# A change to a kernel

A Trainium2 kernel in raw Bass. Each change is traced through the code before it is run; then its result is given, and at the end why.

## The inputs

From the reference program:

~~~python
kernel_name = 'mk_adaln_d2_jaxref_r4_6d753e'
~~~

The reference program's inputs, by name, type and shape:

~~~text
L0_attn_X: float32 [2, 2048, 256]
L0_attn_W_q: float32 [256, 256]
L0_attn_W_k: float32 [256, 256]
L0_attn_W_v: float32 [256, 256]
L0_attn_W_o: float32 [256, 256]
L0_ffn_gate_w: float32 [8, 256]
L0_ffn_expert_w: float32 [8, 256, 256]
L0_c: float32 [2, 256]
L0_wmod: float32 [256, 1536]
L1_attn_key: float32 [512, 4, 256]
L1_attn_value: float32 [512, 4, 256]
L1_attn_u_w: float32 [512, 256]
L1_attn_u_b: float32 [512]
L1_attn_v_w: float32 [512, 256]
L1_attn_v_b: float32 [512]
L1_attn_o_w: float32 [256, 512]
L1_attn_o_b: float32 [256]
L1_attn_pos: float32 [8, 511]
L1_attn_zero: float32 [8, 1]
L1_attn_neg: float32 [8, 511]
L1_ffn_ln_w: float32 [256]
L1_ffn_Wg: float32 [256, 8]
L1_ffn_bg: float32 [8]
L1_ffn_W1a: float32 [8, 256, 1024]
L1_ffn_b1a: float32 [8, 1024]
L1_ffn_W1b: float32 [8, 256, 1024]
L1_ffn_b1b: float32 [8, 1024]
L1_ffn_W2: float32 [8, 1024, 256]
L1_ffn_b2: float32 [8, 256]
L1_c: float32 [2, 256]
L1_wmod: float32 [256, 1536]
~~~

## The kernel

This version passes the check below. Parts that the changes do not touch are left out, as marked.

~~~python
from contextlib import ExitStack
import numpy as np
import concourse.bass as bass
from concourse import mybir
F32 = mybir.dt.float32
BF16 = mybir.dt.bfloat16
I32 = mybir.dt.int32
U32 = mybir.dt.uint32
F32R = mybir.dt.float32r
ACT = mybir.ActivationFunctionType
ALU = mybir.AluOpType
AX = mybir.AxisListType
B, T, D = 2, 2048, 256
NTOK = B * T
P = 128
KT = D // P
CH = 512
TPC = CH // P
NCH = NTOK // CH
CPS = T // CH
NT = NTOK // P
H0, DH = 16, 16
HG = 4
NS = B * H0 // HG
JT = T // P
VW = 32
SPLIT = 3
Q_PARTS = (0, 0, 1, 1, 0, 2)
K_PARTS = (0, 1, 0, 1, 2, 0)
QROWS = DH * len(Q_PARTS)
# ... lines 31 to 37 left out
ST = 512
SPT = ST // P
# ... lines 40 to 43 left out
SIZES = [ST, ST, HT, ST, ST, HT, ST, HT] * 3
NTILES = len(SIZES)
# ... lines 46 to 54 left out
class Count:
    def __init__(self, engine, sem, start=0):
        self.engine, self.sem, self.start, self.n = engine, sem, start, 0
# ... lines 58 to 60 left out
    def wait(self):
        self.engine.wait_ge(self.sem, self.start + self.n)
# ... lines 63 to 65 left out
def first(i):
    return isinstance(i, int) and i == 0
# ... lines 68 to 73 left out
    def sb(self, name, shape, dt=F32):
        return self.stack.enter_context(self.nc.sbuf_tensor(name, shape, dt))
    def ps(self, name, shape, dt=F32):
        return self.stack.enter_context(self.nc.psum_tensor(name, shape, dt))
    def sem(self, name):
        taken = self.nc.alloc_semaphore(name)
        Mem.of_stage.append(taken)
        return taken
SA, CA, GA, SB_, CB, GB = range(6)
def modulation(nc, a, k):
    with ExitStack() as stack:
# ... lines 85 to 92 left out
        loaded = k.constants_loaded
        c_ready, cb_ready, ones_set = m.sem("silu_c_ready"), m.sem("cb_ready"), m.sem("mod_ones_set")
        product, copied, own = m.sem("mod_product"), m.sem("mod_copied"), m.sem("mod_own")
        x_loaded = k.x_loaded
        LOADS = 6
        with nc.Block() as block:
# ... lines 99 to 104 left out
            def _(sp):
                sp.dma_start(cT[:, 0, :, :], a["cT0"]).then_inc(loaded, 16)
                sp.dma_start(cT[:, 1, :, :], a["cT1"]).then_inc(loaded, 16)
                for layer, name in enumerate(("wmod0", "wmod1")):
                    sp.dma_start(wm[:, layer, :, :], a[name].rearrange("(k p) n -> p k n", p=P)).then_inc(loaded, 16)
                sp.dma_start(k.ident[:, :], a["ident"]).then_inc(loaded, 16)
                sp.dma_start(masks[:, :], a["masks"]).then_inc(loaded, 16)
                sp.wait_ge(loaded, 16 * LOADS)
            @block.scalar
            def _(act):
                act.wait_ge(loaded, 16 * LOADS)
# ... lines 116 to 142 left out
            def _(dve):
                nc.vector.memset(ones[:, :], 1.0).then_inc(ones_set, 1)
                dve.wait_ge(ones_set, 1)
# ... lines 146 to 156 left out
                dve.wait_ge(loaded, 16 * LOADS)
                own_n = Count(dve, own)
# ... lines 159 to 164 left out
def guard_gates(nc, k, own, sign, mag):
    for mods in k.mods:
        for which in (GA, GB):
            gate = mods[:, :, which, :]
            own.wait()
            own.add(nc.vector.tensor_scalar(sign, gate, 0.0, 2.0, ALU.is_ge, ALU.mult))
            own.step(nc.vector.scalar_tensor_tensor(out=mag, in0=gate, scalar=-1.0, in1=gate,
                                                    op0=ALU.mult, op1=ALU.max))
            own.step(nc.vector.tensor_scalar(mag, mag, 0.25, None, ALU.max))
            own.step(nc.vector.scalar_tensor_tensor(out=gate, in0=sign, scalar=-1.0, in1=mag,
# ... lines 175 to 177 left out
def aggregate(nc, own, k):
    (mean_e, m2_e), (mean_o, m2_o) = ((k.stats[:, :, i], k.stats[:, :, i + 1]) for i in (1, 4))
    own.add(nc.vector.tensor_tensor(k.mean[:, :], mean_e, mean_o, ALU.add))
    own.add(nc.vector.tensor_tensor(k.spread[:, :], mean_e, mean_o, ALU.subtract))
    own.step(nc.vector.tensor_tensor(k.ve[:, :], m2_e, m2_o, ALU.add))
    own.add(nc.vector.tensor_scalar(k.mean[:, :], k.mean[:, :], 0.5, None, ALU.mult))
    own.add(nc.vector.tensor_scalar(k.ve[:, :], k.ve[:, :], 1.0 / D, EPS, ALU.mult, ALU.add))
    own.step(nc.vector.scalar_tensor_tensor(out=k.spread[:, :], in0=k.spread[:, :], scalar=0.25, in1=k.spread[:, :],
                                            op0=ALU.mult, op1=ALU.mult))
    assert own.n == AGGREGATE_STEPS
# ... lines 188 to 193 left out
def root(nc, pool, k, norm):
# ... lines 195 to 198 left out
    nc.gpsimd.tensor_tensor(k.rstd[:, :], k.ve[:, :], k.neghalf[:, :], ALU.pow).then_inc(k.rstd_ready, 1)
def normalize(nc, k, own, i, h, scale, shift, done):
    for u in range(TPC):
        own.add(nc.vector.tensor_scalar(h[:, u, :], k.x[:, at(i * TPC + u, 1, 1), :].rearrange("p o d -> p (o d)"),
                                        k.mean[:, at(i * TPC + u, 1, 1)], k.rstd[:, at(i * TPC + u, 1, 1)],
                                        ALU.subtract, ALU.mult))
# ... lines 205 to 212 stand in the diff
def load_values(engine, k, s, va, loaded):
    engine.dma_start(va, k.v_scr[s, :, :, :]).then_inc(loaded, 16)
def projections(nc, a, k):
    with ExitStack() as stack:
# ... lines 217 to 224 left out
        parts = m.sb("parts", [P, 2, SPLIT, KT, CH], BF16)
# ... lines 226 to 230 left out
        w_high, w_ready = m.sem("a_w_high"), m.sem("a_w_ready")
        h_ready, turned, hT_high, hT_ready = m.sem("a_h_ready"), m.sem("a_turned"), m.sem("a_hT_high"), m.sem("a_hT_ready")
        qk_psum, v_psum = m.sem("a_qk_psum"), m.sem("a_v_psum")
        qk_taken, rot_ready = m.sem("a_qk_taken"), m.sem("a_rot_ready")
# ... lines 235 to 241 stand in the diff
            chunk(0, 0)
            chunk(1, 1)
            with engine.Fori(1, NCH // 2 - 1) as i:
                chunk(2 * i, 0)
                chunk(2 * i + 1, 1)
            chunk(NCH - 2, 0)
            chunk(NCH - 1, 1)
        def last_chunk(i):
            return isinstance(i, int) and i == NCH - 1
        with nc.Block() as block:
            @block.sync
            def _(sp):
                def store(i):
# ... lines 255 to 257 left out
                    for hg in range(NHG):
                        sp.dma_start(
                            k.v_scr[at(b * NHG + hg, 1, 1), :, at(c, TPC, TPC), :].rearrange("s p u n -> (s p) u n"),
                            va[:, :, HG * hg:HG * hg + HG, :].rearrange("p u h n -> p u (h n)")).then_inc(va_stored, 16)
                    for qk in range(2):
                        sp.wait_ge(last_part, 2 * i + qk + 1)
                        for part in range(SPLIT):
                            sp.dma_start(
                                k.qk_scr[qk, part][at(b, D, D), at(c, CH, CH)].rearrange("(k p) t -> p k t", p=P),
                                parts[:, qk, part, :, :]).then_inc(parts_stored[qk], 16)
                sp.dma_start(raw[:, :, :], a["wqkv"].rearrange("(k p) n -> p k n", p=P)).then_inc(w_loaded, 16)
                sp.dma_start(trig[:, :, :], a["trig"]).then_inc(trig_loaded, 16)
                with sp.Fori(0, NCH) as i:
                    store(i)
                for qk in range(2):
                    sp.wait_ge(parts_stored[qk], 16 * SPLIT * NCH)
                sp.wait_ge(va_stored, 16 * NHG * NCH)
            @block.gpsimd
            def _(pool):
                def add(i, qk):
                    pool.wait_ge(qk_taken, 4 * i + 2 * qk + 2)
                    if not first(i):
                        pool.wait_ge(last_part, 2 * i + qk - 1)
                    nc.gpsimd.tensor_tensor(rem[:, qk, :, :], rot[:, qk, 0, :, :], rot[:, qk, 1, :, :],
                                            ALU.add).then_inc(rot_ready, 1)
                def split_off(i, qk):
                    pool.wait_ge(rounded, 4 * i + 2 * qk + 2)
                    nc.gpsimd.tensor_tensor(parts[:, qk, 2, :, :], rem[:, qk, :, :], parts[:, qk, 1, :, :],
                                            ALU.subtract).then_inc(last_part, 1)
                def chunk(i, par):
                    for qk in range(2):
# ... lines 289 to 294 stand in the diff
                                            ).then_inc(w_ready, 1)
                all_chunks(pool, chunk)
            @block.vector
            def _(dve):
                def norm(i):
                    c = Count(dve, own, AGGREGATE_STEPS + NORM_STEPS * i)
                    if not first(i):
# ... lines 302 to 308 left out
                def rotate(i, qk):
                    for s in range(2):
                        dve.wait_ge(qk_psum, 4 * i + 2 * qk + s + 1)
                        table = trig[:, s, at(i % CPS, CH, CH)]
                        nc.vector.tensor_tensor(rot[:, qk, s, :, :], p_qk[:, s, :, :],
                                                table.unsqueeze(1).to_broadcast([P, KT, CH]),
                                                ALU.mult).then_inc(qk_taken, 1)
                def split(i, qk):
                    dve.wait_ge(rounded, 4 * i + 2 * qk + 1)
                    nc.vector.tensor_tensor(rem[:, qk, :, :], rem[:, qk, :, :], parts[:, qk, 0, :, :],
                                            ALU.subtract).then_inc(rem_ready, 1)
                def chunk(i, par):
                    if not last_chunk(i):
                        norm(i + 1)
                    if first(i):
                        dve.wait_ge(trig_loaded, 16)
                    else:
                        split(i - 1, 1)
                    rotate(i, 0)
                    if not last_chunk(i):
                        rest_of_hT(i + 1, 1 - par)
                    split(i, 0)
                    rotate(i, 1)
                aggregate(nc, Count(dve, own), k).then_inc(k.ve_ready, 1)
                dve.wait_ge(k.rstd_ready, 1)
# ... lines 334 to 336 left out
                nc.vector.memset(va[:, :, :, :], 1.0).then_inc(ones_set, 1)
                all_chunks(dve, chunk)
                split(NCH - 1, 1)
            @block.scalar
            def _(act):
# ... lines 342 to 344 left out
                def take_v(i):
                    act.wait_ge(v_psum, i + 1)
                    if first(i):
                        act.wait_ge(ones_set, 1)
                    else:
                        act.wait_ge(va_stored, 16 * NHG * i)
                    nc.scalar.activation(va[:, :, :, 0:DH], p_v[:, :, :].rearrange("p u (h d) -> p u h d", d=DH),
                                         ACT.Copy).then_inc(va_ready, 1)
                def split(i, qk):
                    act.wait_ge(rot_ready, 2 * i + qk + 1)
                    if not first(i):
                        act.wait_ge(parts_stored[qk], 16 * SPLIT * i)
# ... lines 357 to 381 stand in the diff
                    pe.wait_ge(h_ready, i + 1)
                    if not first(i):
                        pe.wait_ge(hT_ready, i)
                    for kt in range(KT):
# ... lines 386 to 389 left out
                def product(i, par, qk):
                    for s in range(2):
                        if not (first(i) and qk == 0):
                            pe.wait_ge(qk_taken, 4 * i + 2 * qk + s - 1)
                        for mb in range(KT):
                            for kt in range(KT):
                                col = (2 * qk + s) * D + mb * P
# ... lines 397 to 401 left out
                def chunk(i, par):
                    pe.wait_ge(hT_ready, i + 1)
                    if first(i):
                        pe.wait_ge(w_ready, 3)
                    product(i, par, 0)
                    if not first(i):
                        pe.wait_ge(va_ready, i)
                    for u in range(TPC):
                        for kt in range(KT):
                            for wp, hp in PRODUCTS:
                                last = nc.tensor.matmul(p_v[:, u, :], hT[:, par, hp, kt, u * P:(u + 1) * P],
                                                        w[:, wp, kt, 4 * D:5 * D],
                                                        start=(kt, wp, hp) == (0, HI, HI),
                                                        stop=(kt, wp, hp) == (KT - 1, LO, HI))
                    last.then_inc(v_psum, 1)
                    if not last_chunk(i):
                        turn(i + 1)
                    product(i, par, 1)
                turn(0)
                all_chunks(pe, chunk)
UNITS = sum(TPC * (c + 1) for c in range(CPS))
NBUF = 3
def attention(nc, a, k):
    with ExitStack() as stack:
        m = Mem(nc, stack)
        NPROBS, NSCORES = 3, 3
        qa_rest = m.sb("qa", [P, NBUF - 1, HG, T], BF16)
        ka_rest = m.sb("ka", [P, NBUF - 1, HG, T], BF16)
        va_rest = m.sb("va3", [P, NBUF - 1, JT, HG * VW])
        qa = [k.qa0] + [qa_rest[:, n, :, :] for n in range(NBUF - 1)]
        ka = [k.ka0] + [ka_rest[:, n, :, :] for n in range(NBUF - 1)]
        va = [k.va0] + [va_rest[:, n, :, :] for n in range(NBUF - 1)]
# ... lines 434 to 437 left out
        max_parts = m.sb("max_parts", [P, TPC, SPLIT, HG], BF16)
        max_rows = m.sb("max_rows", [SPLIT * HG, 2, CH], BF16)
# ... lines 440 to 445 left out
        scores_ready, probs_ready, probs_used = m.sem("scores_ready"), m.sem("probs_ready"), m.sem("probs_used")
        diag_masked = m.sem("diag_masked")
# ... lines 448 to 451 left out
        ones_set, own, recip_ready = m.sem("ones_set"), m.sem("b_own"), m.sem("recip_ready")
# ... lines 453 to 462 left out
        diag_no = {}
# ... lines 464 to 494 left out
        def output_at(s, n):
            c, j = units[n]
            if j != AFTER_TURN_O or not c and first(s):
# ... lines 498 to 500 left out
        for n, (c, j) in enumerate(units):
            M_ORDER += [("max", u) for pair in range(2) for u in maxima_of(n, pair, True)]
            S_ORDER += [("exp", HG * n + h) for h in range(HG)]
            if n in TURN_MAXIMA:
                S_ORDER.append(("rows", CPS * TURN_MAXIMA[n][1] + TURN_MAXIMA[n][0]))
            if j == AFTER_TURN_O:
                M_ORDER.append(("out", c - 1))
        M_AT, S_AT = {x: i for i, x in enumerate(M_ORDER)}, {x: i for i, x in enumerate(S_ORDER)}
# ... lines 509 to 514 left out
        def wait_m_bank(pe, s, x, more):
            i = M_AT[x] - 2
            if i < 0:
                what, which = M_ORDER[i]
                which -= NMAX if what == "max" else CPS
                if first(s):
# ... lines 521 to 523 left out
            if first(s) and (what, which) == ("out", -1):
# ... lines 525 to 533 left out
        def wait_s_bank(pe, s, x, more):
            i = S_AT[x] - NSCORES
            if i < 0 and first(s):
# ... lines 537 to 539 left out
            if not more and S_ORDER[i][0] == "rows" and S_ORDER[i][1] >= CPS:
                i -= NSCORES
            what, which = S_ORDER[i]
            if what == "rows":
# ... lines 544 to 546 left out
        with nc.Block() as block:
            @block.gpsimd
            def _(pool):
                def load(s):
                    if s >= NBUF:
                        pool.wait_ge(probs_used, UNITS * (s - NBUF + 1))
                    load_scores_rows(pool, k, s, qa[s % NBUF], ka[s % NBUF], stage_loaded[s % NBUF])
                    load_values(pool, k, s, va[s % NBUF][:, :, :], stage_loaded[s % NBUF])
                def mask(s, n):
# ... lines 556 to 558 left out
                        pool.wait_ge(probs_ready, HG * (UNITS * s + n) + h + 1)
                        block_ = probs[:, (UNITS * s + n) % NPROBS, h, lo:lo + P]
                        last = nc.gpsimd.affine_select(block_, block_, pattern=[[1, P]], compare_op=ALU.is_ge, fill=0.0, base=0,
                                                       channel_multiplier=-1)
# ... lines 563 to 576 stand in the diff
                    n = CPS * s + c
                    sp.wait_ge(max_rows_ready, n + 1)
                    sp.dma_start(k.max_scr[c % 2], max_rows[:, c % 2, :]).then_inc(max_stored, 16)
                    sp.wait_ge(max_stored, 16 * n + 16)
                    if not first(n):
                        sp.wait_ge(max_placed, 16 * n)
                    sp.dma_start(qa[buf][QROWS:QROWS + SPLIT, :, c * CH:(c + 1) * CH],
                                 k.max_scr[c % 2].rearrange("(o h) t -> o h t", o=SPLIT)).then_inc(max_placed, 16)
                def stage(s, buf, more, loads):
                    for n in range(UNITS):
                        turned = maxima_turned_at(s, n, more)
                        if turned:
                            place(turned[0], (buf + TURN_MAXIMA[n][1]) % NBUF, turned[1])
# ... lines 590 to 593 left out
            def _(pe):
                def maximum(s, buf, u, at_bank):
                    c, i, bank, hp = max_units[u]
                    width = CH if bank < c else P * (i + 1)
                    for hh in range(2):
                        hd = 2 * hp + hh
                        q0 = (c * TPC + i) * P
                        last = nc.tensor.matmul(p_m[:, at_bank, hh, 0:width], qa[buf][0:QROWS, hd, q0:q0 + P],
                                                ka[buf][0:QROWS, hd, bank * CH:bank * CH + width],
# ... lines 603 to 607 left out
                def scores(s, buf, n, h, more):
# ... lines 609 to 612 left out
                    nc.tensor.matmul(p_s[:, s_bank(x, buf), lo:CH], ka[buf][0:QROWS + SPLIT, h, j * P:(j + 1) * P],
                                     qa[buf][0:QROWS + SPLIT, h, c * CH + lo:(c + 1) * CH],
                                     start=True, stop=True).then_inc(scores_ready, 1)
                def values(s, buf, n):
                    c, j = units[n]
                    lo = max(0, j - TPC * c) * P
                    if n in diag_no:
                        pe.wait_ge(diag_masked, DIAGS * s + diag_no[n] + 1)
                    else:
                        pe.wait_ge(probs_ready, HG * (UNITS * s + n) + HG)
                    if j == 0 and (c or not first(s)):
# ... lines 624 to 628 left out
                def turn_maxima(n, at_bank):
                    pe.wait_ge(max_parts_ready, n + 1)
                    rows = p_s[:, at_bank, :].bitcast(BF16)
                    for i in range(TPC):
                        last = nc.tensor.transpose(rows[0:SPLIT * HG, i * P:(i + 1) * P],
# ... lines 634 to 639 left out
                                                   k.ident[:, :])
                    last.then_inc(o_turned, 1)
                def stage(s, buf, more, loads):
                    nbuf = (buf + 1) % NBUF
# ... lines 644 to 649 stand in the diff
                            if pair:
                                if n:
                                    values(s, buf, n - 1)
                                elif not first(s):
                                    values(s - 1, (buf - 1) % NBUF, UNITS - 1)
# ... lines 655 to 663 left out
                        if turned:
                            x = ("rows", CPS * TURN_MAXIMA[n][1] + TURN_MAXIMA[n][0])
# ... lines 666 to 672 left out
                pe.wait_ge(k.stage0_loaded, 16 * LOADS)
                for u in range(2 * MAX_LEAD):
                    if u >= 2:
                        pe.wait_ge(max_taken, u - 1)
# ... lines 677 to 683 stand in the diff
                pe.wait_ge(max_taken, NMAX * NS)
                turn_outputs(NS - 1, CPS - 1, 0)
            @block.scalar
            def _(act):
                def exponentials(s, buf, n):
                    c, j = units[n]
                    lo = max(0, j - TPC * c) * P
                    if n >= NPROBS or not first(s):
# ... lines 692 to 700 left out
                def take_rows(n, c, at_bank):
                    act.wait_ge(max_turned, n + 1)
                    if not (isinstance(n, int) and n < 2):
                        act.wait_ge(max_stored, 16 * (n - 1))
                    nc.scalar.activation(max_rows[:, c % 2, :], p_s[:, at_bank, :].bitcast(BF16)[0:SPLIT * HG, 0:CH],
                                         ACT.Copy).then_inc(max_rows_ready, 1)
                def stage(s, buf, more, loads):
                    for n, (c, j) in enumerate(units):
# ... lines 709 to 711 left out
                        elif j == AFTER_O and not first(s):
                            take_o(s - 1, CPS - 1, UNITS - 1)
                        turned = maxima_turned_at(s, n, more)
                        if turned:
                            at_bank = s_bank(("rows", CPS * TURN_MAXIMA[n][1] + TURN_MAXIMA[n][0]), buf)
# ... lines 717 to 720 left out
                take_o(NS - 1, CPS - 1, UNITS - 1)
            @block.vector
            def _(dve):
                def take_max(s, u, at_bank):
# ... lines 725 to 727 left out
                    nc.vector.tensor_reduce(out=tile_max[:, 2 * hp:2 * hp + 2, i, bank], in_=p_m[:, at_bank, :, 0:width],
                                            op=ALU.max, axis=AX.X).then_inc(max_taken, 1)
                def split_max(s, c):
                    n = CPS * s + c
                    step = Count(dve, own, MAX_OWN * n)
                    dve.wait_ge(max_taken, NMAX * s + sum(ends_chunk(u) * (u + 1) for u in range(NMAX) if max_units[u][0] == c))
                    if not first(n):
                        dve.wait_ge(max_turned, n)
                    part = [max_parts[:, :, q, :].rearrange("p i h -> p h i") for q in range(SPLIT)]
                    step.step(nc.vector.tensor_reduce(out=row_max[:, :, :], in_=tile_max[:, :, :, 0:c + 1],
                                                      op=ALU.max, axis=AX.X))
# ... lines 739 to 773 left out
                dve.wait_ge(probs_used, UNITS * (NS - 2) + 1)
                guard_gates(nc, k, Count(dve, gates_own), sign, mag)
                divide(NS - 1, CPS - 1, 0)
def output_projection(nc, a, k):
    with ExitStack() as stack:
# ... lines 779 to 790 left out
        with nc.Block() as block:
            @block.sync
            def _(sp):
                def load(i, par):
                    sp.dma_start(xin[:, par, :, :],
                                 a["x"][at(i, CH, CH), :].rearrange("(u p) d -> p u d", p=P)).then_inc(x_loaded[par], 16)
# ... lines 797 to 804 left out
            def _(act):
                def chunk(i):
                    if not first(i):
                        act.wait_ge(turned, i)
                    nc.scalar.activation(still[:, :, :], k.x[:, at(i, TPC, TPC), :], ACT.Copy).then_inc(still_ready, 1)
                    act.wait_ge(turned, i + 1)
                    if not first(i):
                        act.wait_ge(product, i)
                    nc.scalar.activation(aT[:, :, :], p_t[:, :, :], ACT.Copy).then_inc(aT_ready, 1)
# ... lines 814 to 817 left out
            def _(pe):
                def chunk(i):
                    pe.wait_ge(still_ready, i + 1)
                    for kt in range(KT):
                        for u in range(TPC):
                            last = nc.tensor.transpose(p_t[:, kt, u * P:(u + 1) * P], still[:, u, kt * P:(kt + 1) * P],
                                                       k.ident[:, :])
                    last.then_inc(turned, 1)
                    pe.wait_ge(aT_ready, i + 1)
                    if not first(i):
                        pe.wait_ge(scaled, i)
                    for u in range(TPC):
                        for kt in range(KT):
                            last = nc.tensor.matmul(p_o[:, u, :], aT[:, kt, u * P:(u + 1) * P], w[:, kt, :],
                                                    start=kt == 0, stop=kt == KT - 1)
                    last.then_inc(product, 1)
# ... lines 834 to 851 left out
def top1_experts(nc, a, k):
# ... lines 853 to 855 left out
    with ExitStack() as stack:
# ... lines 857 to 863 left out
        top, top_at, same = m.sb("c_top", [P, 1]), m.sb("c_top_at", [P, 1]), m.sb("c_same", [P, E0])
# ... lines 865 to 870 left out
        loaded = m.sem("c_loaded")
# ... lines 872 to 877 left out
        own = m.sem("c_own")
# ... lines 879 to 889 left out
        with nc.Block() as block:
            @block.sync
            def _(sp):
                sp.dma_start(raw_gate[:, :, :], a["gateT"].rearrange("(k p) n -> p k n", p=P)).then_inc(loaded, 16)
                sp.dma_start(iota[:, :], a["iota8"]).then_inc(loaded, 16)
                sp.dma_start(raw[:, :, :], a["expertT"].rearrange("(k p) n -> p k n", p=P)).then_inc(loaded, 16)
                sp.wait_ge(loaded, 16 * LOADS)
# ... lines 897 to 929 left out
            def _(act):
# ... lines 931 to 943 left out
                act.wait_ge(loaded, 16 * LOADS)
# ... lines 945 to 989 left out
            def _(dve):
# ... lines 991 to 1036 left out
                aggregate(nc, Count(dve, own), k).then_inc(k.ve_ready, 1)
                dve.wait_ge(k.rstd_ready, 2)
# ... lines 1039 to 1044 left out
def layer1(nc, a, k):
    with ExitStack() as stack:
# ... lines 1047 to 1074 left out
        same, rest = m.sb("r_same", [P, PAIR, E1]), m.sb("r_rest", [P, PAIR, E1])
# ... lines 1076 to 1082 left out
        count, nhalf, both = m.sb("r_count", [P, E1]), m.sb("r_nhalf", [P, E1]), m.sb("r_both", [P, 2, E1])
        ends, start = m.sb("r_ends", [P, 2, 2, E1]), m.sb("r_start", [P, 2, E1])
        base, tail_f = m.sb("r_base", [P, 2, E1]), m.sb("r_tail_f", [P, E1])
# ... lines 1086 to 1100 left out
        power_set, own = m.sem("l_power_set"), m.sem("l_own")
# ... lines 1102 to 1107 left out
        ve_ready, rstd_ready = m.sem("l_ve_ready"), m.sem("l_rstd_ready")
# ... lines 1109 to 1116 left out
        LAST = CPS - 1
# ... lines 1118 to 1123 left out
        groups = [(c, 0, B) for c in range(LAST)] + [(LAST, 0, 1), (LAST, 1, B)]
# ... lines 1125 to 1132 left out
        with nc.Block() as block:
# ... lines 1134 to 1157 left out
            def _(pool):
# ... lines 1159 to 1161 left out
                def bias_rows(j):
# ... lines 1163 to 1165 left out
                    rows = h[:, j // B % 2, j % B, :, :]
                    nc.gpsimd.tensor_tensor(rows, rows, ob_all[:, :].unsqueeze(1).to_broadcast([P, TPC, D]), ALU.add).then_inc(biased, 1)
                def deviation(j):
                    pool.wait_ge(ve_ready, j + 1)
                    nc.gpsimd.tensor_tensor(k.rstd[:, rows_of(j)], k.ve[:, rows_of(j)], k.neghalf[:, 0:TPC], ALU.pow).then_inc(rstd_ready, 1)
# ... lines 1171 to 1173 left out
                def scatter(g, lo, hi):
                    c, n0, n1 = groups[g]
                    size = (n1 - n0) * TPC
                    for s in range(lo, hi):
# ... lines 1178 to 1180 left out
                        pool.indirect_dma_start(out=k.x_slots[:, :],
                                                out_offset=bass.IndirectOffsetOnAxis(ap=k.slots[:, q, t:t + 1], axis=0),
# ... lines 1183 to 1312 left out
            def _(pe):
# ... lines 1314 to 1358 left out
                def ranks(g):
                    c, n0, n1 = groups[g]
# ... lines 1361 to 1404 left out
            def _(dve):
# ... lines 1406 to 1413 left out
                def center(j, rows, scale, shift, done):
# ... lines 1415 to 1420 left out
                    nc.vector.tensor_tensor(rows, rows, k.mod(1, j % B, shift), ALU.add).then_inc(done, 1)
# ... lines 1422 to 1425 left out
                def center_n(j):
                    dve.wait_ge(rstd_ready, j + 1)
# ... lines 1428 to 1441 left out
                def weigh(j):
# ... lines 1443 to 1445 left out
                    rows = xn_all[:, rows_of(j), :]
# ... lines 1447 to 1484 left out
                def spread(j):
                    rows = rows_of(j)
# ... lines 1487 to 1500 left out
                def choose(g):
                    c, n0, n1 = groups[g]
# ... lines 1503 to 1505 left out
                    dve.wait_ge(logits_taken, B * c + n1)
# ... lines 1507 to 1528 left out
                def place(g):
                    c, n0, n1 = groups[g]
# ... lines 1531 to 1535 left out
                    for q in range(2):
# ... lines 1537 to 1539 left out
                        nc.vector.tensor_copy(dst, slot[:, 0:size].rearrange("p (n u) -> p n u", n=n1 - n0)).then_inc(slots_ready, 1)
# ... lines 1541 to 1626 left out
                for q, place in enumerate((lin, lone_lin[:, :])):
# ... lines 1628 to 1632 left out
                c_own.step(nc.vector.tensor_reduce(out=used[:, :, :], in_=owns[:, :, :, :], op=ALU.add, axis=AX.X))
                for q in range(2):
                    tt(past[:, q, :, :], owns[:, q, :, :], base[:, q, :].unsqueeze(1).to_broadcast([P, NTILES, E1]), ALU.mult)
                c_own.step(nc.vector.tensor_reduce(out=found[:, :, :], in_=past[:, :, :, :], op=ALU.add, axis=AX.X))
# ... lines 1637 to 1642 left out
                c_own.step(nc.vector.tensor_copy(k.rows[:, :], lone_lin[:, :]))
                tt(owns[:, 0, :, :], owns[:, 0, :, :], owns[:, 1, :, :], ALU.add)
                tt(owns[:, 0, :, :], owns[:, 0, :, :], region_no.unsqueeze(1).to_broadcast([P, NTILES, E1]), ALU.mult)
                c_own.step(nc.vector.tensor_reduce(out=used[:, 1, :], in_=owns[:, 0, :, :], op=ALU.add, axis=AX.X))
# ... lines 1647 to 1656 left out
def routed_experts(nc, a, k):
    with ExitStack() as stack:
# ... lines 1659 to 1661 left out
        w1 = m.sb("f_w1", [P, 2, 2 * KT, FF], F32R)
        w2 = m.sb("f_w2", [P, 2, FB, D], F32R)
        b1 = m.sb("f_b1", [P, 2, 2 * FB])
        b2 = m.sb("f_b2", [P, 2, D])
# ... lines 1666 to 1672 stand in the diff
        y = m.sb("f_y", [P, SPT, D])
        p_up = m.ps("p_up", [P, 2, 2, ST])
        p_t = m.ps("f_pt", [P, KT, ST])
        p_y = m.ps("p_y", [P, SPT, D])
# ... lines 1677 to 1683 left out
        y_ready, y_stored = m.sem("f_y_ready"), k.y_stored
        second_ready, y_to_ready, dump_set = m.sem("f_second_ready"), m.sem("f_y_to_ready"), m.sem("f_dump_set")
        blocks_to = [sum(SIZES[:t]) // P for t in range(NTILES + 1)]
# ... lines 1687 to 1702 left out
        with nc.Block() as block:
            @block.sync
            def _(sp):
                def load(t):
                    size, par = SIZES[t], t % 2
                    if t:
                        sp.wait_ge(turned, t)
                        sp.wait_ge(y_to_ready, t)
                    row = sp.value_load(k.rows[0:1, t:t + 1], min_val=0, max_val=NSLOT - ST)
                    sp.dma_start(x[:, 0:size // P, :], k.x_slots[bass.ds(row, size), :].rearrange("(u p) d -> p u d", p=P)
                                 ).then_inc(x_loaded, 16)
                    if t >= 2:
                        sp.wait_ge(w1_ready, PIECES1 * (t - 1))
                        sp.wait_ge(w2_ready, PIECES2 * (t - 1))
                    e = sp.value_load(k.owners[0:1, t:t + 1], min_val=0, max_val=E1 - 1)
                    for ab, src in enumerate((a["W1a"], a["W1b"])):
                        sp.dma_start(raw1[:, par, ab * KT:(ab + 1) * KT, :],
                                     src[bass.ds(e, 1), :, :].rearrange("o (k p) f -> p (o k) f", p=P)
                                     ).then_inc(w1_loaded[par], 16)
                    sp.dma_start(raw2[:, par, :, :], a["W2"][bass.ds(e, 1), :, :].rearrange("o (k p) d -> p (o k) d", p=P)
                                 ).then_inc(w2_loaded[par], 16)
                    if t >= 2:
                        sp.wait_ge(y_ready, t - 1)
                    sp.dma_start(b1[:, par, :], a["b1"][bass.ds(e, 1), :, :].rearrange("o p f -> (o p) f")
                                 ).then_inc(b_loaded[par], 16)
                    sp.dma_start(b2[:, par, :], a["b2"][bass.ds(e, 1), :].rearrange("o d -> (o d)").partition_broadcast(P)
                                 ).then_inc(b_loaded[par], 16)
                load(0)
                load(1)
                for t in range(2, NTILES):
                    load(t)
            @block.tensor
            def _(pe):
# ... lines 1736 to 1772 left out
                for t in range(NTILES):
                    pe.wait_ge(xT_ready, t + 1)
                    for f in range(FB):
# ... lines 1776 to 1780 left out
                        elif t:
# ... lines 1782 to 1825 left out
            def _(dve):
# ... lines 1827 to 1831 left out
                def find_rows(t):
                    blocks = SIZES[t] // P
                    dve.wait_ge(x_loaded, 16 * t + 16)
                    nc.vector.tensor_scalar(second[:, 0:blocks], x[:, 0:blocks, D + 1], k.owner_ids[:, t:t + 1], float(SECOND),
                                            ALU.not_equal, ALU.mult).then_inc(second_ready, 1)
                    nc.vector.scalar_tensor_tensor(out=dump[:, 0:blocks], in0=x[:, 0:blocks, D], scalar=0.0, in1=dump_no[:, 0:blocks],
                                                   op0=ALU.is_equal, op1=ALU.mult).then_inc(second_ready, 1)
                    dve.wait_ge(second_ready, 4 * t + 2)
                    nc.vector.tensor_tensor(dump[:, 0:blocks], dump[:, 0:blocks], x[:, 0:blocks, D], ALU.add
                                            ).then_inc(second_ready, 1)
                    dve.wait_ge(second_ready, 4 * t + 3)
# ... lines 1843 to 1851 stand in the diff
                                            ALU.subtract).then_inc(w2_ready, 1)
                def hide(t, f):
                    n, size = FB * t + f + 1, SIZES[t]
                    dve.wait_ge(gate_ready, n)
# ... lines 1856 to 1861 left out
                def take_y(t):
                    blocks = SIZES[t] // P
                    dve.wait_ge(down_psum, FB * t + FB)
                    if t:
                        dve.wait_ge(y_stored, 16 * blocks_to[t])
                    nc.vector.tensor_tensor(y[:, 0:blocks, :], p_y[:, 0:blocks, :],
                                            b2[:, t % 2, :].unsqueeze(1).to_broadcast([P, blocks, D]), ALU.add).then_inc(y_ready, 1)
                rest_of_x(0)
                rest_of_w2(0, 1)
                for u in range(SPT):
# ... lines 1872 to 1888 left out
            @block.gpsimd
            def _(pool):
                def scatter(t):
                    pool.wait_ge(y_to_ready, t + 1)
# ... lines 1893 to 1899 stand in the diff
                        if which == 1:
                            pool.wait_ge(w_high, PIECES * t + q + 1)
                            nc.gpsimd.tensor_tensor(piece_part(q, LO), piece_raw(q, t % 2), piece_part(q, HI),
                                                    ALU.subtract).then_inc(w1_ready, 1)
# ... lines 1904 to 1906 left out
                pool.wait_ge(y_stored, 16 * blocks_to[NTILES])
def combine(nc, a, k, out):
    with ExitStack() as stack:
# ... lines 1910 to 1912 left out
        loaded, stored = [m.sem(f"g_loaded{i}") for i in range(NCH)], m.sem("g_stored")
# ... lines 1914 to 1916 left out
        with nc.Block() as block:
            @block.sync
            def _(sp):
                for i in range(NCH):
                    for q in range(2):
                        row = q * SECOND + 1 + i * CH
                        sp.dma_start(ys[:, q, rows_of(i), :], k.y_rows[row:row + CH, :].rearrange("(u p) d -> p u d", p=P)
                                     ).then_inc(loaded[i], 16)
                for i in range(NCH):
# ... lines 1926 to 1928 left out
                sp.wait_ge(stored, 16 * NCH)
            @block.scalar
            def _(act):
                for i in range(NCH):
                    act.wait_ge(loaded[i], 16 * 2)
# ... lines 1934 to 1937 left out
            def _(dve):
                for i in range(NCH):
                    rows = res[:, rows_of(i), :]
# ... lines 1941 to 1945 left out
                    nc.vector.tensor_tensor(rows, rows, k.mod(1, i // CPS, GB), ALU.mult).then_inc(gated, 1)
                    dve.wait_ge(gated, i + 1)
                    nc.vector.tensor_tensor(rows, rows, k.x[:, rows_of(i), :], ALU.add).then_inc(done, 1)
class Kept:
    def __init__(self, nc, m):
# ... lines 1951 to 1958 left out
        self.constants_loaded, self.stage0_loaded = m.sem("constants_loaded"), m.sem("stage0_loaded")
        self.y_stored, self.scattered = m.sem("y_stored"), m.sem("x_scattered")
        self.stage_loaded = [m.sem(f"stage_loaded{n}") for n in range(NBUF)]
        self.x_loaded = [m.sem(f"x_loaded{b}") for b in range(B)]
        self.power_set, self.ve_ready, self.rstd_ready = m.sem("power_set"), m.sem("ve_ready"), m.sem("rstd_ready")
        self.scaled, self.x2_ready = m.sem("c_scaled"), m.sem("c_x2_ready")
        self.weights = m.sb("weights", [P, 2, NT])
        self.slots = m.sb("slots", [P, 2, NT], U32)
        self.owners, self.rows = m.sb("owners", [P, NTILES], I32), m.sb("rows", [P, NTILES], I32)
# ... lines 1968 to 1982 left out
    for sem in Mem.of_stage:
        nc.sync.sem_clear(sem)
    for sem in Mem.cleared:
# ... lines 1986 to 1999 left out
                k.qa0, k.ka0 = f.sb("qa0", [P, HG, T], BF16), f.sb("ka0", [P, HG, T], BF16)
                k.va0 = f.sb("va0", [P, JT, HG * VW])
# ... lines 2002 to 2065 left out
~~~

## The check

Each version is built for the chip and then run in the instruction-level simulator with its race detector on. The run must end, and the outputs must be finite and agree with the reference within bounds. A version can fail by a data race, a semaphore race, a deadlock, NaN or inf, wrong values, a read of memory that it has not written, or a refusal by the build. The simulator fills memory that was never written with NaN and refuses most reads of bytes that still belong to an earlier tile.

## Change 1, to the kernel above

~~~diff
--- before.py
+++ after.py
@@ -205,8 +205,9 @@
     own.wait()
     own.step(nc.vector.tensor_tensor(h, h, scale, ALU.mult))
     nc.vector.tensor_tensor(h, h, shift, ALU.add).then_inc(done, 1)
-def load_scores_rows(engine, k, s, qa, ka, loaded):
-    for g, (qp, kp) in enumerate(zip(Q_PARTS, K_PARTS)):
+def load_scores_rows(engine, k, s, qa, ka, loaded, groups=range(len(Q_PARTS))):
+    for g in groups:
+        qp, kp = Q_PARTS[g], K_PARTS[g]
         for dst, qk, part in ((qa, 0, qp), (ka, 1, kp)):
             src = k.qk_scr[qk, part][s * HG * DH:(s + 1) * HG * DH, :].rearrange("(h d) t -> d h t", h=HG)
             engine.dma_start(dst[DH * g:DH * (g + 1), :, :], src).then_inc(loaded, 16)
@@ -235,7 +236,7 @@
         rounded, rem_ready, last_part = m.sem("a_rounded"), m.sem("a_rem_ready"), m.sem("a_last_part")
         va_ready, va_stored = m.sem("a_va_ready"), m.sem("a_va_stored")
         parts_stored = [m.sem(f"a_parts_stored{qk}") for qk in range(2)]
-        own, ones_set = m.sem("a_own"), m.sem("a_ones_set")
+        own, ones_set, ones0_set = m.sem("a_own"), m.sem("a_ones_set"), m.sem("a_ones0_set")
         NHG = H0 // HG
         columns = [slice(0, 2 * D), slice(2 * D, 4 * D), slice(4 * D, 5 * D)]
         def all_chunks(engine, chunk):
@@ -289,6 +290,9 @@
                         add(i, qk)
                         split_off(i, qk)
                 root(nc, pool, k, 0)
+                pool.wait_ge(k.rstd_ready, 1)
+                nc.gpsimd.memset(k.ka0[QROWS:QROWS + SPLIT, :, :], 1.0).then_inc(ones0_set, 1)
+                pool.wait_ge(ones0_set, 1)
                 for n, cols in enumerate(columns):
                     pool.wait_ge(w_high, n + 1)
                     nc.gpsimd.tensor_tensor(w[:, LO, :, cols], raw[:, :, cols], w[:, HI, :, cols], ALU.subtract
@@ -357,25 +361,28 @@
                     nc.scalar.activation(parts[:, qk, 0, :, :], rem[:, qk, :, :], ACT.Copy).then_inc(rounded, 1)
                     act.wait_ge(rem_ready, 2 * i + qk + 1)
                     nc.scalar.activation(parts[:, qk, 1, :, :], rem[:, qk, :, :], ACT.Copy).then_inc(rounded, 1)
-                def load_first_stage():
-                    for qk in range(2):
-                        act.wait_ge(parts_stored[qk], 16 * SPLIT * CPS)
-                    act.wait_ge(va_stored, 16 * NHG * CPS)
-                    load_scores_rows(act, k, 0, k.qa0, k.ka0, k.stage0_loaded)
-                    load_values(act, k, 0, k.va0[:, :, :], k.stage0_loaded)
+                def load_first_stage(third):
+                    if third == 0:
+                        for qk in range(2):
+                            act.wait_ge(parts_stored[qk], 16 * SPLIT * CPS)
+                        act.wait_ge(va_stored, 16 * NHG * CPS)
+                    load_scores_rows(act, k, 0, k.qa0, k.ka0, k.stage0_loaded, range(2 * third, 2 * third + 2))
+                    if third == 2:
+                        load_values(act, k, 0, k.va0[:, :, :], k.stage0_loaded)
                 def chunk(i, par):
-                    if isinstance(i, int) and i == NCH - 2:
-                        load_first_stage()
                     if not last_chunk(i):
                         round_hT(i + 1, 1 - par)
                     take_v(i)
                     split(i, 0)
                     split(i, 1)
+                    if isinstance(i, int) and CPS <= i < CPS + 3:
+                        load_first_stage(i - CPS)
                 act.wait_ge(w_loaded, 16)
                 for cols in columns:
                     nc.scalar.activation(w[:, HI, :, cols], raw[:, :, cols], ACT.Copy).then_inc(w_high, 1)
                 round_hT(0, 0)
-                all_chunks(act, chunk)
+                for i in range(NCH):
+                    chunk(i, i % 2)
             @block.tensor
             def _(pe):
                 def turn(i):
@@ -563,14 +570,17 @@
                     last.then_inc(diag_masked, 1)
                 for s in range(1, NBUF):
                     load(s)
-                for rows in ka:
-                    last = nc.gpsimd.memset(rows[QROWS:QROWS + SPLIT, :, :], 1.0)
-                last.then_inc(ones_set, 1)
                 for s in range(NS):
                     for n in diag_no:
                         mask(s, n)
-                    if s + NBUF < NS:
-                        load(s + NBUF)
+                        if diag_no[n] == 2 * TPC - 1:
+                            if s == 0:
+                                pool.wait_ge(diag_masked, 2 * TPC)
+                                for n1 in range(1, NBUF):
+                                    nc.gpsimd.memset(ka[n1][QROWS:QROWS + SPLIT, :, :], 1.0).then_inc(ones_set, 1)
+                                pool.wait_ge(ones_set, NBUF - 1)
+                            elif s + NBUF - 1 < NS:
+                                load(s + NBUF - 1)
             @block.sync
             def _(sp):
                 def place(s, buf, c):
@@ -644,6 +654,8 @@
                     for n, (c, j) in enumerate(units):
                         if j == 0:
                             pe.wait_ge(max_placed, 16 * (CPS * s + c + 1))
+                            if c == 0 and not first(s):
+                                pe.wait_ge(ones_set, NBUF - 1)
                         for pair in range(2):
                             scores(s, buf, n, 2 * pair, more)
                             scores(s, buf, n, 2 * pair + 1, more)
@@ -677,7 +689,6 @@
                     maximum(0, 0, u, u % 2)
                     if ends_chunk(u):
                         turn_maxima(max_units[u][0], max_units[u][0])
-                pe.wait_ge(ones_set, 1)
                 all_stages(pe, stage)
                 values(NS - 1, (NS - 1) % NBUF, UNITS - 1)
                 pe.wait_ge(att_ready, CPS * NS)
@@ -1666,7 +1677,7 @@
         x = m.sb("f_x", [P, SPT, SW])
         second, dump = m.sb("f_second", [P, SPT]), m.sb("f_dump", [P, SPT])
         dump_no = m.sb("f_dump_no", [P, SPT])
-        y_to = m.sb("f_y_to", [P, 2, SPT], U32)
+        y_to = m.sb("f_y_to", [P, 3, SPT], U32)
         xT = m.sb("f_xT", [P, 2, 2, KT, ST], F32R)
         gate = m.sb("f_gate", [P, 2, ST])
         hidden = m.sb("f_hidden", [P, 2, 2, ST], F32R)
@@ -1843,9 +1854,9 @@
                     nc.vector.tensor_tensor(second[:, 0:blocks], second[:, 0:blocks], dump[:, 0:blocks], ALU.add
                                             ).then_inc(second_ready, 1)
                     dve.wait_ge(second_ready, 4 * t + 4)
-                    if t >= 2:
-                        dve.wait_ge(y_stored, 16 * blocks_to[t - 1])
-                    nc.vector.tensor_copy(y_to[:, t % 2, 0:blocks], second[:, 0:blocks]).then_inc(y_to_ready, 1)
+                    if t >= 3:
+                        dve.wait_ge(y_stored, 16 * blocks_to[t - 2])
+                    nc.vector.tensor_copy(y_to[:, t % 3, 0:blocks], second[:, 0:blocks]).then_inc(y_to_ready, 1)
                 def rest_of_w2(t, q):
                     dve.wait_ge(w_high, PIECES * t + q + 1)
                     nc.vector.tensor_tensor(piece_part(q, LO), piece_raw(q, t % 2), piece_part(q, HI),
@@ -1893,7 +1904,7 @@
                     pool.wait_ge(y_ready, t + 1)
                     for u in range(SIZES[t] // P):
                         pool.indirect_dma_start(out=k.y_rows[:, :],
-                                                out_offset=bass.IndirectOffsetOnAxis(ap=y_to[:, t % 2, u:u + 1], axis=0),
+                                                out_offset=bass.IndirectOffsetOnAxis(ap=y_to[:, t % 3, u:u + 1], axis=0),
                                                 in_=y[:, u, :], in_offset=None).then_inc(y_stored, 16)
                 for t in range(NTILES):
                     for q, (which, n) in enumerate(pieces):
~~~

### Trace

1. The hunks in order:
   - `load_scores_rows` gains `groups`, default all six.
   - New semaphore `ones0_set`.
   - Pool in projections waits `rstd_ready` 1, memsets `k.ka0[96:99]` and waits `ones0_set` 1.
   - ACT splits the first stage's loads into thirds after chunks 4, 5 and 6, and its chunk loop becomes a Python loop.
   - Attention pool: the memset of all `ka` goes. `ka[1]` and `ka[2]` are set in stage 0 after diagonal 7, and later loads become `load(s + 2)` at diagonal 7 of s >= 1.
   - PE waits `ones_set` 2 at unit 0 of non-first stages; its wait for 1 before `all_stages` goes.
   - `y_to` has three slots, with the wait, write index and scatter index changed.

2. `groups`. Thirds 0, 1, 2 give ranges 0-1, 2-3, 4-5. `Q_PARTS[g]`, `K_PARTS[g]` equal the old zip. That is 6 groups times 2 tensors, 12 DMAs, plus one values DMA in third 2, so `stage0_loaded` gets the same total as before. The other caller uses the default.

3. Has DRAM been written when chunk 4 loads it? Stage 0 reads rows 0:64 over all of T, which is batch 0, chunks 0 to 3. ACT waits `parts_stored[qk]` at 16*3*4 = 192 and `va_stored` at 16*4*4 = 256. Could chunk 4's stores fill that count early? Chunk 4's parts are written only after `split(4, qk)` waited for 16*SPLIT*4 = 192. SP's stores for chunk 4 follow `last_part`, which needs those writes. `take_v(4)` likewise waited for 256 before giving SP new values. So 192 and 256 are reached by chunks 0 to 3 alone. Chunk 4 and later store batch 1 rows from 256 on, disjoint from rows 0:64. Thirds 1 and 2 come later on ACT and inherit the waits.

4. ACT loop. For i = 0..7 the arguments are `(i, i % 2)`: 0,0; 1,1; 2,0; ... 7,1, the parities of `all_chunks`. `first(0)` and `last_chunk(7)` hold as before; `round_hT(i + 1, 1 - par)` runs for i up to 6. Other engines keep their own Fori loops and meet ACT only through semaphores with totals in i; SP's loop already has another shape. `CPS <= i < CPS + 3` is 4, 5, 6, each third once. No ACT wait depends on a later ACT action.

5. Memset of `ka0`. QROWS = 16*6 = 96, SPLIT = 3, so partitions 96:99, an SBUF bf16 memset as GpSimd did before. `root` increments `rstd_ready` to 1, so the new wait by the same engine ends; the `ones0_set` wait ends with the memset. Does it meet the DMAs? They write `dst[DH*g:DH*(g+1)]`, highest 96 exclusive; disjoint. The tensor must be allocated here: the earlier version loaded it within this same block. The scope's opening line is left out, but those loads show it live.

6. Does PE see the ones in stage 0, now that `pe.wait_ge(ones_set, 1)` is gone? Pool waits `ones0_set` 1 before its `w_ready` increments. PE in projections waits `w_ready` 3 in chunk 0. Hence memset, pool wait, `w_ready`, PE is a full chain, and the attention PE code follows on the same engine. Nothing writes partitions 96:99 of `ka0` later, since `load(3)` and `load(6)` write 0:96. The removed wait covered no DMA completion, since pool had only issued those loads.

7. `ka[1]`, `ka[2]`. Who reads rows 96:99 first? `scores` reads `ka[buf][0:QROWS + SPLIT]`; `maximum` reads only 0:QROWS, so maxima of stage 1 computed during stage 0 are disjoint from the memset. Printed calls of `scores` use the current `s, buf, n`. In stage 1, n = 0 (c = 0, j = 0), PE waits `ones_set` 2 before them. Each of two memsets increments by one, so 2 means both. For a loop-variable s, `first(s)` is false and the wait is emitted; the value never exceeds 2.

8. Can pool get there? Diagonal indices run 0..15, TPC = 4; index 7 is the eighth mask, and each mask increments `diag_masked` once, so `diag_masked` 8 = `2 * TPC` is met by work already issued. Stage 0's masks need `probs_ready` of stage 0 only, and PE's new wait is in stage 1, so no cycle forms.

9. Moved loads. s = 1..5 issues loads 3..7 (s + 2 < 8), the same set as before (s = 0..4, s + 3). `load(3)` waits `probs_used` 40, at stage 1's diagonal 7. The fortieth use is `values(0, ..., 39)`, issued by PE in stage 1 at n = 0, needing only stage 0 masks. Middle: load(5) at s = 3 waits 120, reached at stage 3's unit 0. Last: load(7) at s = 5 waits 200, likewise. Buffer (s + 2) % 3 is that of stage s - 1, whose reads end with that count. Maxima leading stage s + 2 run in stage s + 1, later than the issue. Would PE in stage s need load(s + 2) before pool's diagonal 7? The stage lookahead reads `nbuf`, stage s + 1, loaded in stage s - 1 or at the start. The exact `stage_loaded` waits are left out, but their totals are unchanged. For buffer 0, load 6 comes after stage 3 was used, so increments of two loads do not mix.

10. `y_to`. Size 3*4*4 = 48 bytes against 32, small growth. Write t = 3 uses slot 0, last read by scatter 0; its wait is `16 * blocks_to[1]`, exactly tile 0. For t = 10: slot 1, tile 7, `blocks_to[8]` covers tiles 0..7. For t = 23: slot 2, tile 20, `blocks_to[21]`. Writes 0, 1, 2 are to fresh slots.

11. Could scatter t - 2 fill the count before scatter t - 3 landed? Scatter of t waits `y_ready` t + 1, and `take_y(t)` first waits `16 * blocks_to[t]`, all earlier tiles. Scatters of successive tiles never overlap, so the count is unambiguous. Did the old stronger wait protect `second` or `dump`? SP issues x of t after `y_to_ready` t, and `find_rows(t)` starts with `x_loaded`, so the copy of t - 1 has finished reading. `y` keeps its own wait in `take_y`. The weaker wait adds no cycle.

12. `ones0_set` takes one more semaphore. The total cannot be formed from the printed lines; a small residual risk.

13. Forecast: no fault is found. The riskiest new access is PE's stage-0 read of `ka0[96:99]` without `ones_set`; `pool.wait_ge(ones0_set, 1)` before the `w_ready` increments closes it. The version should pass.

Verdict before the run: it passes the check (chance of passing: 88 in 100).

### Result

The version passed the check. It also gave the right result on a Trainium2 chip.

## Why change 1 passed

A near version failed with a data race:

~~~text
RaceCondition: Serialization hazard (Pool instruction with Q7 core 6 writing SBUF partitions 96-111 then Pool instruction with Q7 core 0 writing SBUF partitions 96-111): the earlier instruction is Pool instruction #104 and engine Pool is only synchronized with Pool instructions through #96 when the current instruction issues; two Q7 cores both reading, or both writing, the same 16 SBUF partitions at the same time can corrupt data and hang the Pool engine (seen on trn2 hardware). Make the Pool engine wait for the earlier instruction's completion before it issues the current one.
Earlier instruction:
[cut]
~~~

From that version to this one:

~~~diff
--- before.py
+++ after.py
@@ -576,7 +576,8 @@
                         if diag_no[n] == 2 * TPC - 1:
                             if s == 0:
-                                for rows in ka[1:]:
-                                    last = nc.gpsimd.memset(rows[QROWS:QROWS + SPLIT, :, :], 1.0)
-                                last.then_inc(ones_set, 1)
+                                pool.wait_ge(diag_masked, 2 * TPC)
+                                for n1 in range(1, NBUF):
+                                    nc.gpsimd.memset(ka[n1][QROWS:QROWS + SPLIT, :, :], 1.0).then_inc(ones_set, 1)
+                                pool.wait_ge(ones_set, NBUF - 1)
                             elif s + NBUF - 1 < NS:
                                 load(s + NBUF - 1)
@@ -655,5 +656,5 @@
                             pe.wait_ge(max_placed, 16 * (CPS * s + c + 1))
                             if c == 0 and not first(s):
-                                pe.wait_ge(ones_set, 1)
+                                pe.wait_ge(ones_set, NBUF - 1)
                         for pair in range(2):
                             scores(s, buf, n, 2 * pair, more)
~~~

The easiest place to break is the GpSimd memset of partitions 96 to 98 beside masks on all 128 partitions. In `mask`, `affine_select` starts at partition 0, so core 6 serves 96-111. The memset of `ka[n1][QROWS:QROWS + SPLIT, :, :]` starts at 96, so its core 0 serves those partitions. The tensors are disjoint; the clash is over cores on one group of partitions.

The near version issued the memsets straight after the mask. Its message reports core 6 writing 96-111, then core 0, with Pool synchronized only through #96 and the earlier instruction #104. A core 6 on 96-111 belongs to an instruction that starts at partition 0, and a core 0 there to one that starts at 96. The `ka0` memset is the same in both versions and this one passes, so the pair is a mask's `affine_select` and a memset of `ka[1:]`, most likely the first.

Here `pool.wait_ge(diag_masked, 2 * TPC)` waits for the eighth mask first. `pool.wait_ge(ones_set, NBUF - 1)` keeps the next mask behind both memsets, which share one start and so one core map. In projections, `pool.wait_ge(k.rstd_ready, 1)` and `pool.wait_ge(ones0_set, 1)` bracket the `ka0` memset the same way.

The deciding rule, no two Q7 cores both reading or both writing the same 16 partitions at once, comes from the message. The GPSIMD page says that consecutive Pool instructions are no barrier between cores, and of the consequences it names only a stale read of what another core wrote.

The trace in hindsight. The forecast was right, but the trace closed the central risk only in part. Step 5 brackets the `ka0` memset with its waits and then tests byte overlap alone; step 8 treats the `diag_masked` wait purely as a deadlock question, and step 7 treats `ones_set` as ordering for PE. None asks which Q7 core serves partitions 96-111. Step 13 names PE's read of `ka0` as the riskiest access and so passes over the Pool neighbours.

Recounted and holding: 13 load DMAs, 192 and 256, 40, 120 and 200, eight masks, 48 bytes. Steps 5 and 9 rested partly on left-out lines, and step 12 on an unseen semaphore total; the result settles that the build accepts it.

To carry over. When a GpSimd memset starting at a nonzero partition is moved between GpSimd instructions starting at 0, map each one's cores from its own start partition and check for a completion wait on both sides, even where the tensors are disjoint.
